# A change to a kernel

A Trainium2 kernel in raw Bass. Each change is traced through the code before it is run; then its result is given, and at the end why.

## The inputs

From the reference program:

~~~python
kernel_name = 'mk_flamingo_gated_d4_seqx_r8_c74a87'
~~~

The reference program's inputs, by name, type and shape:

~~~text
x: float32 [16, 128, 256]
ctx_2048: float32 [16, 128, 256]
mask_BxS2_bk0: bool [16, 128]
g_xattn: float32 [4]
g_ffn: float32 [4]
L0_xattn_decay: float32 []
L0_xattn_W_in: float32 [256, 256]
L0_xattn_b_in: float32 [256]
L0_xattn_W_out: float32 [256, 256]
L0_xattn_b_out: float32 [256]
L0_xattn_gamma: float32 [256]
L0_xattn_beta: float32 [256]
L0_ffn_weight: float32 [256, 256]
L0_ffn_scale_weight: float32 [256]
L0_ffn_bias: float32 [256]
L1_ffn_router_w: float32 [16, 256]
L1_ffn_w_gate: float32 [16, 256, 176]
L1_ffn_w_up: float32 [16, 256, 176]
L1_ffn_w_down: float32 [16, 176, 256]
L1_ffn_sh_gate: float32 [256, 704]
L1_ffn_sh_up: float32 [256, 704]
L1_ffn_sh_down: float32 [704, 256]
L1_ffn_sh_gate_w: float32 [256, 1]
L2_xattn_Wq: float32 [256, 256]
L2_xattn_Wk: float32 [256, 256]
L2_xattn_Wv: float32 [256, 256]
L2_ffn_wa: float32 [256, 16]
L2_ffn_rg: float32 [16, 256, 128]
L2_ffn_rgb: float32 [16, 128]
L2_ffn_rw1: float32 [16, 256, 128]
L2_ffn_rb1: float32 [16, 128]
L2_ffn_rw2: float32 [16, 128, 256]
L2_ffn_rb2: float32 [16, 256]
L2_ffn_sg: float32 [2, 256, 128]
L2_ffn_sgb: float32 [2, 128]
L2_ffn_sw1: float32 [2, 256, 128]
L2_ffn_sb1: float32 [2, 128]
L2_ffn_sw2: float32 [2, 128, 256]
L2_ffn_sb2: float32 [2, 256]
L3_xattn_gamma: float32 []
L3_ffn_gate_weight: float32 [16, 256]
L3_ffn_expert_bias: float32 [16]
L3_ffn_gate_proj: float32 [16, 128, 256]
L3_ffn_up_proj: float32 [16, 128, 256]
L3_ffn_down_proj: float32 [16, 256, 128]
L3_ffn_shared_gate: float32 [128, 256]
L3_ffn_shared_up: float32 [128, 256]
L3_ffn_shared_down: float32 [256, 128]
~~~

## The kernel

This version passes the check below. Parts that the changes do not touch are left out, as marked.

~~~python
from contextlib import ExitStack
import concourse.bass as bass
from concourse import mybir
F32 = mybir.dt.float32
BF16 = mybir.dt.bfloat16
I32 = mybir.dt.int32
U8 = mybir.dt.uint8
ALU = mybir.AluOpType
ACT = mybir.ActivationFunctionType
AX = mybir.AxisListType
ds = bass.ds
P = 128
NB = 16
D = 256
C = D // P
# ... lines 16 to 28 left out
class Chain:
    def __init__(self, eng, sem, base=0):
        self.eng, self.sem, self.base, self.n = eng, sem, base, 0
    def __call__(self, ins):
        ins.then_inc(self.sem, 1)
        self.n += 1
        self.eng.wait_ge(self.sem, self.base + self.n)
        return ins
def flat(ap):
    return ap.rearrange("p a b -> p (a b)")
class At:
    def __init__(self, k, j=None, steps=NB // 2 - 1):
        self.k, self.j, self.steps = k, j, steps
        self.u = k % 2
    def count(self, each, plus=0):
        if self.j is None:
            return self.k * each + plus
        return self.j * (2 * each) + (self.k * each + plus)
    def of(self, view):
        view = view[:]
        if self.j is None:
            return view[:, self.k:self.k + 1]
        lo = self.k - self.k % 2
        dims = "abcd"[:len(view.shape) - 2]
        pairs = view[:, lo:lo + 2 * self.steps].rearrange(f"p (j u) {' '.join(dims)} -> p j u {' '.join(dims)}", u=2)
        return pairs[:, ds(self.j, 1), self.k % 2]
# ... lines 55 to 62 left out
def each_batch(eng, body):
    body(None, At(0), At(1))
    with eng.Fori(0, NB // 2 - 1) as j:
        body(At(0, j), At(1, j), At(2, j))
        body(At(1, j), At(2, j), At(3, j))
    body(At(NB - 2), At(NB - 1), None)
def each_batch_far(eng, body):
    steps = NB // 2 - 2
# ... lines 71 to 80 left out
def _build(nc, io, top):
    def sb(name, shape, dt=F32, at=None):
        return (at or top).enter_context(nc.sbuf_tensor(name, shape, dt))
    WEIGHTS = 20 * (C * 2 * 176 + 2 * D)
    bank = [top.enter_context(nc.psum_tensor(f"bank{i}", [P, 512], F32)) for i in range(8)]
    x = sb("x", [P, NB, D])
    xn = sb("xn", [P, NB, D])
    ctx = sb("ctx", [P, NB, D])
    ctxT = sb("ctxT", [P, NB, C, P])
    weights = sb("weights", [P, WEIGHTS])
    ident = sb("ident", [P, P])
    ones = sb("ones", [P, P])
    neg_half = sb("neg_half", [P, 64])
    stats = sb("stats", [P, NB, 6])
    var = sb("var", [P, 2, NB])
    nmean = sb("nmean", [P, NB])
    rstd = sb("rstd", [P, NB])
    comb = sb("comb", [P, NB, 20])
    xs = sb("xs", [P, 2, D])
    xT = sb("xT", [P, 2, C, P])
    pack = sb("pack", [P, sum(n for _, n in PACKED)])
    small, at = {"mask": sb("mask", [P, NB, P], U8), "l2_b2": sb("l2_b2", [18, D])}, 0
    for k, n in PACKED:
        view = pack[:, at:at + n]
        small[k] = view.rearrange("p (c n) -> p c n", c=C) if k in CHUNKED else view
# ... lines 106 to 116 left out
    tg_x = sb("tg_x", [P, 4])
    tg_f = sb("tg_f", [P, 4])
    NCH, CH = 6, 18 * 256 // 6
    x_loaded, ctx_loaded, ctxT_loaded, pack_loaded, rest_loaded = (
        top.enter_context(nc.semaphore(n)) for n in ("x_loaded", "ctx_loaded", "ctxT_loaded", "pack_loaded",
# ... lines 122 to 133 left out
        gu, dn, _ = moe_views(layer)
# ... lines 135 to 139 left out
        space, at, limit = (pack, [begin], end) if layer == 1 else (weights, [18 * (C * 2 * 128 + D)], WEIGHTS)
        def carve(shape):
            n = 1
            for k in shape[1:]:
                n *= k
            view = space[0:shape[0], at[0]:at[0] + n]
            at[0] += n
            assert at[0] <= limit
            if len(shape) > 2:
                names = "abcd"[:len(shape) - 1]
                view = view.rearrange(f"p ({' '.join(names)}) -> p {' '.join(names)}",
                                      **{k: v for k, v in zip(names, shape[1:])})
            return view
# ... lines 153 to 202 left out
    def norm_tile(out, src, t):
        return nc.vector.tensor_scalar(out, t.of(src).rearrange("p a d -> p (a d)"),
                                       t.of(nmean[:]), t.of(rstd[:]), ALU.add, ALU.mult)
# ... lines 206 to 209 left out
                sem(n) for n in ("own", "pe", "e", "summed", "cw", "sumT", "inT"))
            fin = [[sem(f"{n}{i}") for n in ("fin", "var", "rstd")] for i in range(2)]
# ... lines 212 to 315 left out
                sem(n) for n in ("normed", "turned", "xT", "y", "own", "added", "w", "fin", "var", "rstd"))
# ... lines 317 to 324 left out
                def turn(t):
                    pe.wait_ge(normed, t.count(1, 1))
                    for c in range(C):
                        last = nc.tensor.transpose(bank[t.u][:, c * P:(c + 1) * P], xs[:, t.u, c * P:(c + 1) * P],
                                                   ident[:])
                    last.then_inc(turned, 1)
# ... lines 331 to 347 left out
                def body(prev, t, nxt, far):
                    act.wait_ge(turned, t.count(1, 1))
                    nc.scalar.copy(flat(xT[:, t.u]), bank[t.u][:, 0:D]).then_inc(xT_ready, 1)
# ... lines 351 to 373 left out
    def masked_attention():
        with ExitStack() as st:
            sem = lambda n: st.enter_context(nc.semaphore(f"l1a_{n}"))
            (normed, turned, xT_ready, s_ready, shift_ready, exp_ready, e_turned, eT_ready, y_ready, own,
             added, *fin) = (sem(n) for n in ("normed", "turned", "xT", "s", "shift", "exp", "et", "eT", "y", "own",
                                              "added", "fin", "var", "rstd"))
# ... lines 380 to 382 left out
            total = sb("total", [P, 2], F32, st)
# ... lines 384 to 386 left out
            eT = sb("eT", [P, 2, P], F32, st)
# ... lines 388 to 391 left out
            def _(sp):
                rows = slots_in.rearrange("(t p) d -> p t d", p=P)
# ... lines 394 to 400 left out
            def _(pe):
                pe.wait_ge(ctxT_loaded, 16)
                def scores(b):
                    pe.wait_ge(normed, b.count(1, 1))
                    for c in range(C):
                        last = nc.tensor.transpose(bank[b.u][:, c * P:(c + 1) * P], xs[:, b.u, c * P:(c + 1) * P],
                                                   ident[:])
                    last.then_inc(turned, 1)
                    pe.wait_ge(xT_ready, b.count(1, 1))
                    for c in range(C):
                        last = nc.tensor.matmul(bank[2 + b.u][:, 0:P], xT[:, b.u, c, :], flat(b.of(ctxT)[:, :, c, :]),
                                                start=(c == 0), stop=(c == C - 1))
                    last.then_inc(s_ready, 1)
                def body(prev, b, nxt, far):
                    if prev is None:
                        scores(b)
                    if nxt:
                        scores(nxt)
                    pe.wait_ge(exp_ready, b.count(1, 1))
                    nc.tensor.transpose(bank[4 + b.u][:, 0:P], e[:, b.u, :], ident[:]).then_inc(e_turned, 1)
                    pe.wait_ge(eT_ready, b.count(1, 1))
                    nc.tensor.matmul(bank[6 + b.u][:, 0:D], eT[:, b.u, :], flat(b.of(ctx)), start=True,
                                     stop=True).then_inc(y_ready, 1)
                each_batch_far(pe, body)
            @block.scalar
            def _(act):
                def copy(b):
                    act.wait_ge(turned, b.count(1, 1))
                    nc.scalar.copy(flat(xT[:, b.u]), bank[b.u][:, 0:D]).then_inc(xT_ready, 1)
                def body(prev, b, nxt, far):
                    if prev is None:
                        copy(b)
                    if nxt:
                        copy(nxt)
                    act.wait_ge(shift_ready, b.count(1, 1))
                    nc.scalar.activation(e[:, b.u, :], score[:, b.u, :], ACT.Exp, bias=shift[:, b.u:b.u + 1],
                                         accum_out=total[:, b.u:b.u + 1]).then_inc(exp_ready, 1)
                each_batch_far(act, body)
            @block.vector
            def _(dve):
# ... lines 441 to 445 left out
                def masked(b, base):
                    step = Chain(dve, own, base)
                    mk = flat(b.of(mask))
# ... lines 449 to 456 left out
                def body(prev, b, nxt, far):
# ... lines 458 to 468 left out
                    at = 10 if nxt else 6
# ... lines 470 to 480 left out
    def many_heads():
        H, HD, W = 32, 8, 8 * 9
        carve = carver()
        with ExitStack() as st:
            sem = lambda n: st.enter_context(nc.semaphore(f"l2a_{n}"))
# ... lines 486 to 488 left out
                sem(n) for n in ("normed", "cs", "turned", "xT", "p", "sq", "sum", "pow", "v", "qk", "qkt", "k",
                                 "q", "s", "e", "pv", "pvT", "back", "o", "added", "own", "mk", "fin", "var", "rstd"))
# ... lines 491 to 498 left out
            rowmask = carve([P, 4])
            v = [carve([P, H * (W + HD + 1)]) for _ in range(2)]
            e = carve([P, 2, 4, P])
            inv = carve([P, H])
            o = carve([P, H, HD])
            block = st.enter_context(nc.Block())
            PROJ, Q_T, S, PV = (bank[1], bank[5]), bank[2], bank[3:5], bank[6:8]
# ... lines 506 to 510 left out
            def _(pool):
                nc.gpsimd.memset(rowmask[:], 1.0).then_inc(mask_ready, 1)
                for i in range(2):
                    nc.gpsimd.memset(v[i][:], 0.0).then_inc(mask_ready, 1)
                pool.wait_ge(mask_ready, 3)
                for i in range(2):
                    nc.gpsimd.memset(own_columns[i][:, :, HD], 1.0).then_inc(mask_ready, 1)
                pool.wait_ge(mask_ready, 5)
                for g in range(4):
                    rm = rowmask[32 * g:32 * g + 32]
                    nc.gpsimd.affine_select(out=rm, in_=rm, compare_op=ALU.is_ge, fill=0.0, base=0,
                                            pattern=[[-HD, 4]], channel_multiplier=1).then_inc(mask_ready, 1)
                pool.wait_ge(mask_ready, 9)
                for g in range(4):
                    rm = rowmask[32 * g:32 * g + 32]
                    nc.gpsimd.affine_select(out=rm, in_=rm, compare_op=ALU.is_ge, fill=0.0, base=HD - 1,
                                            pattern=[[HD, 4]], channel_multiplier=-1).then_inc(mask_ready, 1)
                pool.wait_ge(mask_ready, 13)
                finish_pool(pool, *fin[1:])
                def roots(b, free):
                    if free is not None:
                        pool.wait_ge(qk_turned, free)
                    nc.gpsimd.tensor_copy(cT[:, b.u].rearrange("p c m -> p (c m)"),
                                          b.of(ctxT).rearrange("p a c m -> p (a c m)")).then_inc(c_staged, 1)
                    pool.wait_ge(sum_ready, b.count(1, 1))
                    nc.gpsimd.tensor_tensor(rn[:], ss[:], neg_half[:], ALU.pow).then_inc(pow_done, 1)
                def body(prev, b, nxt, far):
                    if prev is None:
                        roots(b, None)
                        roots(nxt, None)
                    if far:
                        roots(far, b.count(1, 1))
                each_batch_far(pool, body)
            @block.tensor
            def _(pe):
                def turn(b):
                    pe.wait_ge(normed, b.count(1, 1))
                    for c in range(C):
                        last = nc.tensor.transpose(bank[0][:, c * P:(c + 1) * P], xs[:, b.u, c * P:(c + 1) * P],
                                                   ident[:])
                    last.then_inc(turned, 1)
                def product(out, lhs, w):
                    for c in range(C):
                        last = nc.tensor.matmul(out, lhs[:, c, :], small[w][:, c, :], start=(c == 0),
# ... lines 555 to 561 left out
                def turn_qk(b):
                    product(bank[0][:, D:2 * D], cT[:, b.u], "l2_wv")
                    pe.wait_ge(qk_ready, b.count(1, 1))
                    for i, out in enumerate((Q_T, bank[0])):
                        for c in range(C):
                            last = nc.tensor.transpose(out[:, c * P:(c + 1) * P], qk[:, i, c * P:(c + 1) * P], ident[:])
                    last.then_inc(qk_turned, 1)
                def turn_back(b):
                    pe.wait_ge(pvT_ready, b.count(1, 1))
                    for t in range(4):
                        last = nc.tensor.transpose(PV[b.u][:, t * W:(t + 1) * W], pvT[0:W, t * P:(t + 1) * P],
                                                   ident[0:W, 0:W])
                    last.then_inc(turned_back, 1)
                def body(prev, b, nxt, far):
# ... lines 576 to 581 left out
                    for n in range(8 + 1):
                        if n < 8:
                            c, g = divmod(n, 4)
                            rows = slice(32 * g, 32 * g + 32)
                            if n == 0:
                                pe.wait_ge(q_spread, b.count(2, 2))
                                pe.wait_ge(k_ready, b.count(1, 1))
                            nc.tensor.matmul(S[n % 2][:], kT[rows, b.u, c, :],
                                             qm[b.u][rows, c].rearrange("p j q -> p (j q)"), start=True, stop=True,
                                             tile_position=(32 * g, 0)).then_inc(s_ready, 1)
                        if n >= 1:
                            m = n - 1
                            pe.wait_ge(e_ready, b.count(8, m + 1))
                            if m == 0:
                                pe.wait_ge(v_ready, b.count(1, 1))
                            for j in range(4):
                                t, i = divmod(4 * m + j, 8)
                                at = t * 8 * (W + HD + 1) + i * W
                                last = nc.tensor.matmul(PV[b.u][0:W, t * P:(t + 1) * P], v[b.u][:, at:at + W],
                                                        e[:, m % 2, j, :], start=(i == 0), stop=(i == 7))
                            last.then_inc(pv_done, 1)
                        if n == 1 and far:
                            turn(far)
                        if n == 2 and far:
                            project(far)
                        if n == 2 and prev:
                            turn_back(prev)
                        if n == 5 and nxt:
                            turn_qk(nxt)
                    if nxt is None:
                        turn_back(b)
                each_batch_far(pe, body)
            @block.scalar
            def _(act):
                def copy_x(b):
                    act.wait_ge(turned, b.count(1, 1))
                    nc.scalar.copy(flat(xT[:, 0]), bank[0][:, 0:D]).then_inc(xT_ready, 1)
# ... lines 619 to 621 left out
                def copy_v_k(b):
                    act.wait_ge(qk_turned, b.count(1, 1))
                    nc.scalar.copy(own_columns[b.u][:, :, 0:HD],
                                   bank[0][:, D:2 * D].rearrange("p (h d) -> p h d", h=H)).then_inc(v_ready, 1)
                    nc.scalar.copy(flat(kT[:, b.u]), bank[0][:, 0:D]).then_inc(k_ready, 1)
                def copy_sums(b):
                    act.wait_ge(pv_done, b.count(8, 8))
                    nc.scalar.copy(pvT[0:W, :], PV[b.u][0:W, :]).then_inc(pvT_ready, 1)
                act.wait_ge(mask_ready, 5)
                def body(prev, b, nxt, far):
                    if prev is None:
# ... lines 633 to 638 left out
                    for n in range(8):
                        act.wait_ge(s_ready, b.count(8, n + 1))
                        nc.scalar.activation(e[:, n % 2].rearrange("p j q -> p (j q)"), S[n % 2][:], ACT.Exp,
                                             scale=HD ** -0.5).then_inc(e_ready, 1)
# ... lines 643 to 650 left out
                    if nxt is None:
                        copy_sums(b)
                each_batch_far(act, body)
            @block.vector
            def _(dve):
                finish_vector(dve, *fin)
                dve.wait_ge(mask_ready, 13)
                def norm(b):
                    norm_tile(xs[:, b.u, :], x, b).then_inc(normed, 1)
                def sums(b):
                    dve.wait_ge(squared, b.count(1, 1))
                    nc.vector.tensor_reduce(ss[:], sq.rearrange("p (h d) -> p h d", d=HD), AX.X,
                                            ALU.add).then_inc(own, 1)
                    dve.wait_ge(own, b.count(1, 1))
                    nc.vector.tensor_scalar(ss[:], ss[:], 1.0 / HD, 1e-6, ALU.mult, ALU.add).then_inc(sum_ready, 1)
                def scale(b):
                    dve.wait_ge(pow_done, b.count(1, 1))
                    nc.vector.tensor_tensor(qk.rearrange("p i (h d) -> p (i h) d", h=H),
                                            PROJ[b.u][:].rearrange("p (h d) -> p h d", d=HD),
                                            rn[:].unsqueeze(2).broadcast_to([P, 2 * H, HD]),
                                            ALU.mult).then_inc(qk_ready, 1)
                def spread(b):
                    dve.wait_ge(qk_turned, b.count(1, 1))
                    for c in range(C):
                        nc.vector.tensor_tensor(qm[b.u][:, c],
                                                Q_T[:, c * P:(c + 1) * P].unsqueeze(1).broadcast_to([P, 4, P]),
                                                rowmask[:].unsqueeze(2).broadcast_to([P, 4, P]),
                                                ALU.mult).then_inc(q_spread, 1)
                def finish(b):
                    dve.wait_ge(turned_back, b.count(1, 1))
                    pv = PV[b.u][:, 0:H * (HD + 1)].rearrange("p (h d) -> p h d", h=H)
                    nc.vector.reciprocal(inv[:], pv[:, :, HD]).then_inc(o_ready, 1)
                    dve.wait_ge(o_ready, b.count(2, 1))
                    nc.vector.tensor_tensor(o[:], pv[:, :, 0:HD], inv[:].unsqueeze(2).broadcast_to([P, H, HD]),
                                            ALU.mult).then_inc(o_ready, 1)
                    dve.wait_ge(o_ready, b.count(2, 2))
                    nc.vector.scalar_tensor_tensor(flat(b.of(x)), flat(o[:]), tg_x[:, 2:3], flat(b.of(x)), ALU.mult,
                                                   ALU.add).then_inc(added, 1)
                    dve.wait_ge(added, b.count(1, 1))
                    nc.vector.bn_stats(flat(b.of(stats)), flat(b.of(x)))
                def body(prev, b, nxt, far):
                    if prev is None:
                        norm(b)
                        norm(nxt)
                        sums(b)
                        scale(b)
                        sums(nxt)
                        spread(b)
                    if far:
                        dve.wait_ge(turned, b.count(1, 1))
                        norm(far)
                    if nxt:
                        scale(nxt)
                    if prev:
                        finish(prev)
                    if far:
                        sums(far)
                    if nxt:
                        spread(nxt)
                    if nxt is None:
                        finish(b)
# ... lines 712 to 896 stand in the diff
        router = small[f"l{layer}_router"]
        with ExitStack() as st:
            sem = lambda n: nc.alloc_semaphore(f"r{layer}_{n}")
            turned, xT_ready, l_ready, own, act_done, to_act, taken = (
                sem(n) for n in ("turned", "xT", "l", "own", "act", "ta", "taken"))
            carve = carver(layer)
            lg = carve([P, NB, R])
            prob = carve([P, NB, PAD])
            rep = carve([P, NB, PAD])
            row = carve([P, 3, NB])
            sel = carve([P, NB, NE])
            acc = carve([P, NE, NB])
            go_on = carve([P, NE, NB])
            nt = carve([P, 2, NE])
            before = carve([P, P])
            normed, xn_ready, *fin = (sem(n) for n in ("normed", "xn", "fin", "var", "rstd"))
            sel_ready, counted, tri_ready = (sem(n) for n in ("sel", "counted", "tri"))
            block = st.enter_context(nc.Block())
            @block.gpsimd
            def _(pool):
                nc.gpsimd.memset(before[:], 1.0).then_inc(tri_ready, 1)
                pool.wait_ge(tri_ready, 1)
                nc.gpsimd.affine_select(out=before[:], in_=before[:], compare_op=ALU.is_gt, fill=0.0, base=0,
                                        pattern=[[1, P]], channel_multiplier=-1).then_inc(tri_ready, 1)
                pool.wait_ge(tri_ready, 2)
                finish_pool(pool, *fin[1:])
            @block.tensor
            def _(pe):
                def turn(b):
                    pe.wait_ge(normed, b.count(1, 1))
                    for c in range(C):
                        last = nc.tensor.transpose(bank[b.u][:, c * P:(c + 1) * P], xs[:, b.u, c * P:(c + 1) * P],
                                                   ident[:])
                    last.then_inc(turned, 1)
                def body(prev, b, nxt, far):
                    if prev is None:
                        turn(b)
                    if nxt:
                        turn(nxt)
                    pe.wait_ge(xT_ready, b.count(1, 1))
                    pe.wait_ge(taken, b.count(1, 1))
                    for c in range(C):
                        last = nc.tensor.matmul(bank[2 + b.u][:, 0:R], xT[:, b.u, c, :], router[:, c, :],
                                                start=(c == 0), stop=(c == C - 1))
                    last.then_inc(l_ready, 1)
                each_batch_far(pe, body)
                pe.wait_ge(tri_ready, 2)
                pe.wait_ge(sel_ready, 1)
                nc.tensor.matmul(bank[2][:, 0:D], before[:], flat(sel[:]), start=True, stop=True)
                nc.tensor.matmul(bank[3][:, 0:D], ones[:], sel[:].rearrange("p t e -> p e t"), start=True,
                                 stop=True).then_inc(counted, 1)
            @block.scalar
            def _(act):
                def body(prev, b, nxt, far):
                    act.wait_ge(turned, b.count(1, 1))
                    nc.scalar.copy(flat(xT[:, b.u]), bank[b.u][:, 0:D]).then_inc(xT_ready, 1)
                each_batch_far(act, body)
                act.wait_ge(to_act, 1)
                if layer == 1:
                    nc.scalar.activation(prob[:, :, 0:NE], prob[:, :, 0:NE], ACT.Exp).then_inc(act_done, 1)
# ... lines 957 to 960 left out
            def _(dve):
                bc = lambda a, n=NE: a.unsqueeze(2).broadcast_to([P, NB, n])
                nc.vector.memset(prob[:], FILL).then_inc(own, 1)
                nc.vector.memset(best[:], FILL).then_inc(own, 1)
                finish_vector(dve, *fin)
                dve.sem_inc(taken, 2)
                def body(prev, b, nxt, far):
                    if prev is None:
                        norm_tile(xs[:, 0, :], x, b).then_inc(normed, 1)
                        norm_tile(xs[:, 1, :], x, nxt).then_inc(normed, 1)
                    if far:
                        dve.wait_ge(turned, b.count(1, 1))
                        norm_tile(xs[:, far.u, :], x, far).then_inc(normed, 1)
                    norm_tile(flat(b.of(xn)), x, b).then_inc(xn_ready, 1)
                    dve.wait_ge(l_ready, b.count(1, 1))
                    nc.vector.tensor_copy(flat(b.of(lg)), bank[2 + b.u][:, 0:R]).then_inc(taken, 1)
# ... lines 977 to 979 left out
                dve.wait_ge(own, 2)
                step = Chain(dve, own, 2)
                if layer == 1:
                    step(nc.vector.tensor_reduce(row[:, 0, :], lg[:, :, 0:NE], AX.X, ALU.max))
# ... lines 984 to 986 left out
                    step(nc.vector.tensor_reduce(row[:, 0, :], prob[:, :, 0:NE], AX.X, ALU.add))
                    step(nc.vector.reciprocal(row[:, 0, :], row[:, 0, :]))
                    step(nc.vector.tensor_tensor(prob[:, :, 0:NE], prob[:, :, 0:NE], bc(row[:, 0, :]), ALU.mult))
                    score = prob[:, :, 0:NE]
                else:
# ... lines 992 to 996 left out
                    else:
                        g4 = prob[:, :, 0:NE].rearrange("p t (g i) -> p t g i", g=4)
                        step(nc.vector.tensor_tensor(prob[:, :, 0:NE], score,
                                                     small["l3_ebias"][:].unsqueeze(1).broadcast_to([P, NB, NE]),
# ... lines 1001 to 1030 left out
                for i in range(NB):
                    nc.vector.max(best[:, i, :], prob[:, i, 0:NE]).then_inc(own, 1)
                step.n += NB
                dve.wait_ge(own, 2 + step.n)
                step(nc.vector.memset(best[:, :, m["k"]:8], FILL))
                for i in range(NB):
                    nc.vector.match_replace(rep[:, i, :], best[:, i, :], prob[:, i, :], TAKEN).then_inc(own, 1)
                step.n += NB
                dve.wait_ge(own, 2 + step.n)
# ... lines 1040 to 1108 left out
        step = Chain(pool, own)
# ... lines 1110 to 1120 left out
    def slot_experts(layer):
        m = MOE[layer]
        I, parts = m["I"], m["parts"]
        k, shared, first, routed = shape_of(layer)
        total = first + routed
        gu_w, dn_w, kp = moe_views(layer)
        func = ACT.Gelu if layer == 2 else ACT.Silu
        U = 4 if layer == 1 else 8
        turns = total // U - 1
        with ExitStack() as st:
            sem = lambda n: nc.alloc_semaphore(f"m{layer}_{n}")
# ... lines 1132 to 1146 left out
            GU, HT, Y, XT = bank[0:2], bank[2:4], bank[4:6], bank[6:8]
# ... lines 1148 to 1150 left out
            class Tile:
# ... lines 1152 to 1155 left out
                def there(self):
                    return self.j is not None or 0 <= self.c < total
                def count(self, plus=1):
                    return self.c + plus if self.j is None else self.j * U + (self.c + plus)
                def count_dma(self, plus=1):
                    turn = (self.c // U + plus) * 16
                    return turn if self.j is None else self.j * 16 + turn
                def of(self, view):
                    if self.j is None:
                        return view[:, self.c:self.c + 1]
                    lo = self.c - self.c % U
                    names = " ".join("abcd"[:len(view.shape) - 2])
                    v = view[:, lo:lo + U * turns].rearrange(f"p (j u) {names} -> p j u {names}", u=U)
                    return v[:, ds(self.j, 1), self.c % U]
# ... lines 1170 to 1188 left out
            def _(sp):
# ... lines 1190 to 1196 left out
                rows = slots_in[0:routed * P].rearrange("(j u p) d -> p j u d", p=P, u=U)
# ... lines 1198 to 1202 left out
            def _(pe):
# ... lines 1204 to 1211 left out
                def turn_x(n):
                    pe.wait_ge(loaded[n.c % U], n.count_dma())
                    for c in range(C):
                        last = nc.tensor.transpose(XT[n.c % 2][:, c * P:(c + 1) * P],
                                                   flat(xg[n.c % U])[:, c * P:(c + 1) * P], ident[:])
                    last.then_inc(turned, 1)
                def gate_up(n, e):
                    out = GU[n.c % 2][:, 0:2 * I]
                    pe.wait_ge(xT_ready, n.count())
                    for c in range(C):
                        last = nc.tensor.matmul(out, xT[:, n.c % 2, c, :], flat(gu_w[:, ds(e, 1), c, :]),
# ... lines 1223 to 1271 left out
                def step(n):
                    for part, n in ((copy_x, n), (gate, n - 1), (copy_h, n - 2), (store_y, n - 4)):
                        if n.there():
                            part(n)
# ... lines 1276 to 1290 left out
                def step(n):
                    for part, n in ((hidden, n - 1), (copy_y, n - 3)):
                        if n.there():
                            part(n)
# ... lines 1295 to 1305 left out
            own = sem("own")
# ... lines 1307 to 1315 left out
                    def turn(t):
                        nc.tensor.transpose(CT[t % 2][0:E, 0:P], comb[:, t, 0:E], ident[:]).then_inc(c_turned, 1)
# ... lines 1318 to 1332 left out
            added = sem("added")
# ... lines 1334 to 1404 left out
def kernel(**inputs):
# ... lines 1406 to 1458 left out
    io["slots_in"] = nc.dram_tensor("slots_in", [ROUTED * P, D], F32, kind="Internal").ap()
    io["slots_out"] = nc.dram_tensor("slots_out", [TILES * P, D], F32, kind="Internal").ap()
# ... lines 1461 to 1463 left out
~~~

## The check

Each version is built for the chip and then run in the instruction-level simulator with its race detector on. The run must end, and the outputs must be finite and agree with the reference within bounds. A version can fail by a data race, a semaphore race, a deadlock, NaN or inf, wrong values, a read of memory that it has not written, or a refusal by the build. The simulator fills memory that was never written with NaN and refuses most reads of bytes that still belong to an earlier tile.

## Change 1, to the kernel above

~~~diff
--- before.py
+++ after.py
@@ -712,185 +712,240 @@
                 each_batch_far(dve, body)
     def channel_heads():
         H, HD, L = 8, 16, D
-        scale = HD ** -0.5
-        G, N = 4, 8
+        G, N, AHEAD, SB, TB = 4, 8, 14, 3, 3
         carve = carver()
         with ExitStack() as st:
             sem = lambda n: st.enter_context(nc.semaphore(f"l3a_{n}"))
-            (normed, k_spread, v_ready, s_ready, m_ready, e_ready, e_turned, eT_ready, pv_done, i_ready, o_ready,
-             o_turned, out_ready, added, mask_ready, *fin) = (
-                sem(n) for n in ("normed", "ks", "v", "s", "m", "e", "et", "eT", "pv", "i", "o", "ot", "out", "added",
-                                 "mk", "fin", "var", "rstd"))
+            (factors, normed, k_ready, v_ready, s_ready, m_ready, m_turned, xm_ready, st_ready, e_ready, pv_done,
+             pv_copied, o_turned, i_ready, o_ready, back, added, mask_ready, cleared, own, *fin) = (
+                sem(n) for n in ("f", "normed", "k", "v", "s", "m", "mt", "xm", "st", "e", "pv", "pvc", "ot", "i", "o",
+                                 "back", "added", "mk", "clr", "own", "fin", "var", "rstd"))
+            half = carve([P, 2])
+            minus = carve([P, 2])
+            rs = carve([P, 2, NB])
+            nm = carve([P, 2, NB])
+            xh = [carve([P, 2, L]) for _ in range(2)]
+            xm = [carve([P, 2, L]) for _ in range(2)]
             km = [carve([P, 2, L]) for _ in range(2)]
-            rowmask = carve([P, 2, L])
-            mx = carve([P, 4, 2])
-            e = [carve([P, 2, L]) for _ in range(4)]
-            eT = carve([P, 2, 4, P])
-            v = [carve([P, C, H * (P + HD)]) for _ in range(2)]
-            total = carve([P, 2, 2, H])
-            o = carve([P, 2, H, HD])
-            out = carve([P, L])
+            v = [carve([P, C, G, 2, 32]) for _ in range(2)]
+            peak = [carve([P, 2, 2 * P]) for _ in range(2)]
+            eT = carve([P, N, 2, L])
+            pv = carve([P, 2, L])
+            inv = carve([P, 2, 2 * G])
+            o = carve([P, L])
             gf = carve([P, 1])
             block = st.enter_context(nc.Block())
-            S = (bank[0], bank[1], bank[5], bank[7])
-            PV, E_T, O_T = bank[3:5], bank[2], bank[6]
+            S, ST, PV, T = bank[0:SB], bank[SB:SB + TB], bank[6], bank[7]
+            def steps():
+                for t in range(-AHEAD, N * (NB + 1) + 2):
+                    yield t, t // N, t % N
+            def there(b):
+                return 0 <= b < NB
             @block.sync
             def _(sp):
                 load_experts(sp, 3)
             @block.gpsimd
             def _(pool):
-                nc.gpsimd.memset(rowmask[:], -scale).then_inc(mask_ready, 1)
+                nc.gpsimd.memset(half[:], 1.0).then_inc(mask_ready, 1)
+                nc.gpsimd.memset(minus[:], 0.0).then_inc(mask_ready, 1)
                 for i in range(2):
-                    nc.gpsimd.memset(v[i][:], 0.0).then_inc(mask_ready, 1)
-                pool.wait_ge(mask_ready, 3)
+                    nc.gpsimd.memset(v[i][:], 1.0).then_inc(mask_ready, 1)
+                pool.wait_ge(mask_ready, 4)
                 for g in range(G):
-                    rm = rowmask[32 * g:32 * g + 32]
-                    nc.gpsimd.affine_select(out=rm, in_=rm, compare_op=ALU.is_ge, fill=0.0, base=0,
-                                            pattern=[[-HD, 2], [0, L]], channel_multiplier=1).then_inc(mask_ready, 1)
-                pool.wait_ge(mask_ready, 3 + G)
+                    rows = slice(32 * g, 32 * g + 32)
+                    nc.gpsimd.affine_select(out=half[rows], in_=half[rows], compare_op=ALU.is_ge, fill=0.0, base=0,
+                                            pattern=[[-HD, 2]], channel_multiplier=1).then_inc(mask_ready, 1)
+                    nc.gpsimd.affine_select(out=minus[rows], in_=minus[rows], compare_op=ALU.not_equal, fill=-1.0,
+                                            base=-HD, pattern=[[HD, 2]], channel_multiplier=1).then_inc(mask_ready, 1)
+                pool.wait_ge(mask_ready, 4 + 2 * G)
                 for g in range(G):
-                    rm = rowmask[32 * g:32 * g + 32]
-                    nc.gpsimd.affine_select(out=rm, in_=rm, compare_op=ALU.is_ge, fill=0.0, base=HD - 1,
-                                            pattern=[[HD, 2], [0, L]], channel_multiplier=-1).then_inc(mask_ready, 1)
-                pool.wait_ge(mask_ready, 3 + 2 * G)
+                    rows = slice(32 * g, 32 * g + 32)
+                    nc.gpsimd.affine_select(out=half[rows], in_=half[rows], compare_op=ALU.is_ge, fill=0.0,
+                                            base=HD - 1, pattern=[[HD, 2]], channel_multiplier=-1
+                                            ).then_inc(mask_ready, 1)
+                pool.wait_ge(mask_ready, 4 + 3 * G)
                 finish_pool(pool, *fin[1:])
-                def prep(b, free):
-                    if free is not None:
-                        pool.wait_ge(pv_done, free)
+                def keys(b):
                     for j in range(2):
-                        nc.gpsimd.tensor_tensor(km[b.u][:, j, :], flat(b.of(ctx)), rowmask[:, j, :],
-                                                ALU.mult).then_inc(k_spread, 1)
-                    for c in range(C):
-                        nc.gpsimd.tensor_copy(v[b.u][:, c, :].rearrange("p (h w) -> p h w", h=H)[:, :, 0:HD],
-                                              flat(b.of(ctxT)[:, :, c, :]).rearrange("p (h d) -> p h d", h=H)
+                        nc.gpsimd.tensor_scalar(km[b % 2][:, j, :], ctx[:, b, :], half[:, j:j + 1], minus[:, j:j + 1],
+                                                ALU.mult, ALU.add).then_inc(k_ready, 1)
+                def queries_side(b):
+                    for j in range(2):
+                        nc.gpsimd.tensor_copy(v[b % 2][:, :, :, j, HD * j:HD * j + HD],
+                                              ctxT[:, b].rearrange("p c (g j d) -> p c g j d", g=G, j=2)[:, :, :, j, :]
                                               ).then_inc(v_ready, 1)
-                def body(prev, b, nxt):
-                    if prev is None:
-                        prep(b, None)
-                    if nxt:
-                        prep(nxt, prev and prev.count(N, N))
-                each_batch(pool, body)
+                for b in range(NB):
+                    if b >= 2:
+                        pool.wait_ge(st_ready, N * (b - 1))
+                    keys(b)
+                    if b >= 2:
+                        pool.wait_ge(pv_done, C * (b - 1))
+                    queries_side(b)
             @block.tensor
             def _(pe):
-                def scores(b, n):
-                    qh, g = divmod(n, G)
-                    rows = slice(32 * g, 32 * g + 32)
-                    if n == 0:
-                        pe.wait_ge(normed, b.count(1, 1))
-                        pe.wait_ge(k_spread, b.count(2, 2))
-                        pe.wait_ge(v_ready, b.count(2, 2))
-                    nc.tensor.matmul(S[n % 4][:], xs[rows, b.u, qh * P:(qh + 1) * P],
-                                     km[b.u][rows].rearrange("p j l -> p (j l)"), start=True, stop=True,
-                                     tile_position=(32 * g, 0)).then_inc(s_ready, 1)
-                def turn(b, n):
-                    pe.wait_ge(e_ready, b.count(2 * N, 2 * n + 2))
-                    if not (b.j is None and b.k == 0 and n == 0):
-                        pe.wait_ge(eT_ready, b.count(N, n))
+                def turn_peaks(b):
+                    pe.wait_ge(m_ready, N * (b + 1))
+                    if b >= 3:
+                        pe.wait_ge(added, b - 2)
                     for j in range(2):
-                        for c in range(C):
-                            k = j * C + c
-                            last = nc.tensor.transpose(E_T[:, k * P:(k + 1) * P],
-                                                       e[n % 4][:, j, c * P:(c + 1) * P], ident[:])
-                    last.then_inc(e_turned, 1)
-                def values(b, n):
-                    qh, g = divmod(n, G)
-                    pe.wait_ge(eT_ready, b.count(N, n + 1))
+                        for qh in range(2):
+                            last = nc.tensor.transpose(T[:, j * L + qh * P:j * L + (qh + 1) * P],
+                                                       peak[b % 2][:, qh, j * P:(j + 1) * P], ident[:])
+                    last.then_inc(m_turned, 1)
+                def values(b, c):
+                    pe.wait_ge(e_ready, N * b + G * (c + 1))
+                    if c == 0:
+                        pe.wait_ge(v_ready, 2 * (b + 1))
+                        if b:
+                            pe.wait_ge(pv_copied, b)
                     for j in range(2):
-                        h = 2 * g + j
-                        for c in range(C):
-                            last = nc.tensor.matmul(PV[b.u][:, qh * P:(qh + 1) * P], v[b.u][:, c, h * P:(h + 1) * P],
-                                                    eT[:, n % 2, j * C + c, :], start=(h == 0 and c == 0),
-                                                    stop=(h == H - 1 and c == C - 1))
+                        for g in range(G):
+                            last = nc.tensor.matmul(PV[32 * g:32 * g + 32, j * L:(j + 1) * L], v[b % 2][:, c, g, j, :],
+                                                    eT[:, c * G + g, j, :], start=(c == 0 and j == 0),
+                                                    stop=(c == C - 1), skip_group_check=True,
+                                                    tile_position=(0, 32 * g))
                     last.then_inc(pv_done, 1)
+                def turn_values(b):
+                    pe.wait_ge(pv_copied, b + 1)
+                    if there(b + 2):
+                        pe.wait_ge(xm_ready, b + 3)
+                    for j in range(2):
+                        for qh in range(2):
+                            last = nc.tensor.transpose(T[:, j * L + qh * P:j * L + (qh + 1) * P],
+                                                       pv[:, j, qh * P:(qh + 1) * P], ident[:])
+                    last.then_inc(o_turned, 1)
                 def turn_back(b):
-                    pe.wait_ge(o_ready, b.count(1, 1))
+                    pe.wait_ge(o_ready, 2 * (b + 1))
                     for qh in range(2):
-                        last = nc.tensor.transpose(O_T[:, qh * P:(qh + 1) * P],
-                                                   o[:, qh].rearrange("p h d -> p (h d)"), ident[:])
-                    last.then_inc(o_turned, 1)
-                def body(prev, b, nxt):
-                    for n in range(N):
-                        scores(b, n)
-                        if n >= 2:
-                            turn(b, n - 2)
-                        elif prev:
-                            turn(prev, N - 2 + n)
-                        if n >= 3:
-                            values(b, n - 3)
-                        elif prev:
-                            values(prev, N - 3 + n)
-                        if n == 5 and prev:
-                            turn_back(prev)
-                    if nxt is None:
-                        turn(b, N - 2)
-                        values(b, N - 3)
-                        turn(b, N - 1)
-                        values(b, N - 2)
-                        values(b, N - 1)
-                        turn_back(b)
-                each_batch(pe, body)
+                        last = nc.tensor.transpose(T[:, qh * P:(qh + 1) * P], o[:, qh * P:(qh + 1) * P], ident[:])
+                    last.then_inc(back, 1)
+                for t, b, n in steps():
+                    s = t + AHEAD
+                    tiles = []
+                    if s < N * NB:
+                        bs, ns = divmod(s, N)
+                        if ns == 0:
+                            pe.wait_ge(normed, 2 * (bs + 1))
+                        if s >= SB:
+                            pe.wait_ge(m_ready, s - SB + 1)
+                    if there(b):
+                        if n == 0:
+                            pe.wait_ge(xm_ready, b + 1)
+                            pe.wait_ge(k_ready, 2 * (b + 1))
+                        if t >= TB:
+                            pe.wait_ge(e_ready, t - TB + 1)
+                    for j in range(2):
+                        if s < N * NB:
+                            qh, g = divmod(ns, G)
+                            rows = slice(32 * g, 32 * g + 32)
+                            last = nc.tensor.matmul(S[s % SB][:, j * L:(j + 1) * L],
+                                                    xh[bs % 2][rows, j, qh * P:(qh + 1) * P], ctx[rows, bs, :],
+                                                    start=True, stop=True, tile_position=(32 * g, 0))
+                            if j == 1:
+                                last.then_inc(s_ready, 1)
+                        if there(b):
+                            c, g = divmod(n, G)
+                            rows = slice(32 * g, 32 * g + 32)
+                            last = nc.tensor.matmul(ST[t % TB][:, j * L:(j + 1) * L],
+                                                    km[b % 2][rows, j, c * P:(c + 1) * P], xm[b % 2][rows, j, :],
+                                                    start=True, stop=True, tile_position=(32 * g, 0))
+                            if j == 1:
+                                last.then_inc(st_ready, 1)
+                    if n == 2 and there(b - 1):
+                        values(b - 1, 1)
+                    if n == 3 and there(b + 1):
+                        turn_peaks(b + 1)
+                    if n == 5 and there(b - 1):
+                        turn_values(b - 1)
+                    if n == 6 and there(b):
+                        values(b, 0)
+                    if n == 7 and there(b - 1):
+                        turn_back(b - 1)
             @block.scalar
             def _(act):
-                def body(prev, b, nxt):
-                    for n in range(N):
-                        qh, g = divmod(n, G)
-                        act.wait_ge(m_ready, b.count(N, n + 1))
-                        for j in range(2):
-                            nc.scalar.activation(e[n % 4][:, j, :], S[n % 4][:, j * L:(j + 1) * L], ACT.Exp,
-                                                 bias=mx[:, n % 4, j:j + 1], scale=-1.0,
-                                                 accum_out=total[:, b.u, qh, 2 * g + j:2 * g + j + 1]
-                                                 ).then_inc(e_ready, 1)
-                each_batch(act, body)
+                def norm(b):
+                    for j in range(2):
+                        nc.scalar.activation(xh[b % 2][:, j, :], x[:, b, :], ACT.Identity, bias=nm[:, j, b:b + 1],
+                                             scale=rs[:, j, b:b + 1]).then_inc(normed, 1)
+                act.wait_ge(factors, 1)
+                norm(0)
+                norm(1)
+                for t, b, n in steps():
+                    if there(b):
+                        act.wait_ge(st_ready, t + 1)
+                        if b and n % G == 0:
+                            act.wait_ge(pv_done, C * (b - 1) + n // G + 1)
+                        nc.scalar.activation(eT[:, n].rearrange("p j q -> p (j q)"), ST[t % TB][:], ACT.Exp,
+                                             scale=HD ** -0.5).then_inc(e_ready, 1)
+                    if n == 3 and there(b - 1):
+                        act.wait_ge(pv_done, C * b)
+                        if b >= 2:
+                            act.wait_ge(o_turned, b - 1)
+                        nc.scalar.copy(pv[:].rearrange("p j q -> p (j q)"), PV[:]).then_inc(pv_copied, 1)
+                    if n == 6 and b + 3 >= 2 and there(b + 3):
+                        act.wait_ge(xm_ready, b + 2)
+                        norm(b + 3)
             @block.vector
             def _(dve):
-                nc.vector.tensor_tensor(gf[:], small["l3_gamma"], tg_x[:, 3:4], ALU.mult)
+                step = Chain(dve, own)
+                step(nc.vector.tensor_tensor(gf[:], small["l3_gamma"], tg_x[:, 3:4], ALU.mult))
+                for i in range(2):
+                    nc.vector.memset(peak[i][:], 0.0).then_inc(cleared, 1)
                 finish_vector(dve, *fin)
-                def extremes(b, n):
-                    dve.wait_ge(s_ready, b.count(N, n + 1))
-                    nc.vector.tensor_reduce(mx[:, n % 4, :], S[n % 4][:].rearrange("p (j l) -> p j l", j=2), AX.X,
-                                            ALU.min).then_inc(m_ready, 1)
-                def copy(b, n):
-                    dve.wait_ge(e_turned, b.count(N, n + 1))
-                    nc.vector.tensor_copy(eT[:, n % 2].rearrange("p a q -> p (a q)"),
-                                          E_T[:]).then_inc(eT_ready, 1)
+                dve.wait_ge(mask_ready, 4 + 3 * G)
+                for j in range(2):
+                    step(nc.vector.tensor_scalar(rs[:, j, :], rstd[:], half[:, j:j + 1], None, ALU.mult))
+                step(nc.vector.tensor_tensor(nm[:, 0, :], rs[:, 0, :], nmean[:], ALU.mult))
+                nc.vector.tensor_tensor(nm[:, 1, :], rs[:, 1, :], nmean[:], ALU.mult).then_inc(factors, 1)
+                dve.wait_ge(cleared, 2)
+                def peaks(s):
+                    b, n = divmod(s, N)
+                    qh, g = divmod(n, G)
+                    dve.wait_ge(s_ready, s + 1)
+                    if n == 0 and b >= 2:
+                        dve.wait_ge(m_turned, b - 1)
+                    at = HD + 32 * g
+                    step_j = P - HD
+                    nc.vector.tensor_reduce(peak[b % 2][:, qh, at:at + step_j + 1:step_j],
+                                            S[s % SB][:].rearrange("p (j l) -> p j l", j=2), AX.X,
+                                            ALU.max).then_inc(m_ready, 1)
+                def put_peaks(b):
+                    dve.wait_ge(m_turned, b + 1)
+                    if b >= 2:
+                        dve.wait_ge(st_ready, N * (b - 1))
+                    nc.vector.tensor_tensor(xm[b % 2][:].rearrange("p j q -> p (j q)"),
+                                            xh[b % 2][:].rearrange("p j q -> p (j q)"), T[:],
+                                            ALU.add).then_inc(xm_ready, 1)
                 def divide(b):
-                    dve.wait_ge(e_ready, b.count(2 * N, 2 * N))
-                    tot = flat(total[:, b.u])
-                    nc.vector.reciprocal(tot, tot).then_inc(i_ready, 1)
-                    dve.wait_ge(i_ready, b.count(1, 1))
-                    nc.vector.tensor_copy(o[:].rearrange("p q h d -> p (q h) d"),
-                                          tot.unsqueeze(2).broadcast_to([P, 2 * H, HD])).then_inc(o_ready, 1)
+                    dve.wait_ge(o_turned, b + 1)
+                    sums = T[:, HD:HD + 2 * (L - HD)].rearrange("p (j s) -> p j s", j=2)[:, :, 0:L - HD:32]
+                    nc.vector.reciprocal(inv[:], sums).then_inc(i_ready, 1)
+                    if b:
+                        dve.wait_ge(back, b)
+                    dve.wait_ge(i_ready, b + 1)
+                    for j in range(2):
+                        own_rows = slice(HD * j, HD * j + HD)
+                        nc.vector.tensor_tensor(
+                            o[:].rearrange("p (k w) -> p k w", w=32)[:, :, own_rows],
+                            T[:, j * L:(j + 1) * L].rearrange("p (k w) -> p k w", w=32)[:, :, own_rows],
+                            inv[:, j].unsqueeze(2).broadcast_to([P, 2 * G, HD]), ALU.mult).then_inc(o_ready, 1)
                 def add(b):
-                    dve.wait_ge(o_turned, b.count(1, 1))
-                    dve.wait_ge(pv_done, b.count(N, N))
-                    nc.vector.tensor_scalar(out[:], PV[b.u][:, 0:L], gf[:, 0:1], None, ALU.mult).then_inc(out_ready, 1)
-                    dve.wait_ge(out_ready, b.count(2, 1))
-                    nc.vector.tensor_tensor(out[:], out[:], O_T[:, 0:L], ALU.mult).then_inc(out_ready, 1)
-                    dve.wait_ge(out_ready, b.count(2, 2))
-                    nc.vector.tensor_tensor(flat(b.of(x)), flat(b.of(x)), out[:], ALU.add).then_inc(added, 1)
-                    dve.wait_ge(added, b.count(1, 1))
-                    nc.vector.bn_stats(flat(b.of(stats)), flat(b.of(x)))
-                def body(prev, b, nxt):
-                    if prev is None:
-                        norm_tile(xs[:, b.u, :], x, b).then_inc(normed, 1)
-                    for n in range(N):
-                        extremes(b, n)
-                        if n >= 2:
-                            copy(b, n - 2)
-                        elif prev:
-                            copy(prev, N - 2 + n)
-                        if prev and n == 3:
-                            divide(prev)
-                        if prev and n == 7:
-                            add(prev)
-                        if nxt and n == 5:
-                            norm_tile(xs[:, nxt.u, :], x, nxt).then_inc(normed, 1)
-                    if nxt is None:
-                        copy(b, N - 2)
-                        copy(b, N - 1)
-                        divide(b)
-                        add(b)
-                each_batch(dve, body)
+                    dve.wait_ge(back, b + 1)
+                    nc.vector.scalar_tensor_tensor(x[:, b, :], T[:, 0:L], gf[:, 0:1], x[:, b, :], ALU.mult,
+                                                   ALU.add).then_inc(added, 1)
+                for t, b, n in steps():
+                    s = t + AHEAD - 1
+                    if n == 0 and there(b - 2):
+                        add(b - 2)
+                    if n == 1 and there(b - 2):
+                        dve.wait_ge(added, b - 1)
+                        nc.vector.bn_stats(stats[:, b - 2, :], x[:, b - 2, :])
+                    if n == 4 and there(b + 1):
+                        put_peaks(b + 1)
+                    if n == 6 and there(b - 1):
+                        divide(b - 1)
+                    if 0 <= s < N * NB:
+                        peaks(s)
     def route(layer):
         m = MOE[layer]
         R = 17 if layer == 1 else 16
~~~

### Trace

1. Diff order.
   - Semaphores: a new set is declared.
   - Carves: half, minus, rs, nm, xh, xm, km, v, peak, eT, pv, inv, o and gf.
   - Banks: S = 0-2, ST = 3-5, PV = 6, T = 7.
   - Pool: builds masks, km and v.
   - PE: scores, transposed scores, peak turn, values, value turn and turn back, scheduled by `steps()` with t from -14 to 137.
   - ACT: writes xh, the exp into eT, and the copy of PV to pv.
   - DVE: factors, peaks, put_peaks, divide and add, with bn_stats.

2. Space. Old carve: 1024+512+8+2048+1024+4608+64+512+256+1 = 10057 floats. New carve: 2+2+32+32+5*1024 (xh, xm, km, v, peak)+4096+512+16+256+1 = 10069. The printed non-layer-1 carver starts at 18*768 = 13824 and WEIGHTS is 24320, so 10496 floats are free. It fits, with 427 floats (1708 bytes) over.

3. Masks. half[p,j] is 1 where the row within its 32-group is in 16j..16j+15. `minus` uses base -16, pattern +16j and channel +p, so it is -1 at row 16 for j=0 and row 0 for j=1, in the opposite half. mask_ready runs 4, 12, 16, and the final wait is 4+3*4 = 16. DVE waits for 16 before reading half. Closed.

4. Peaks. `at = HD + 32 * g` with step 112 gives columns 16+32g and 128+32g. After the turn these are row 16+32g of j=0 and row 32g of j=1, which are exactly the -1 rows of km. The other columns were cleared, and `cleared` reaches 2 before the first reduce. ST is therefore k.q - max, and the exp scale is 0.25. The old form gave the same exponent.

5. Values. v holds 16 value columns and 16 ones per (g,j). For j=0, c=0, `start` clears quadrant g of the whole bank. The Trainium skill's PSUM page says a matmul without first_mm then overwrites clear columns and adds on set ones. So j=1, c=0 overwrites and c=1 accumulates. Each g has its own quadrant. Correct.

6. Divide. `T[:, HD:HD+480]` split as (2, 240) and stepped by 32 gives 16+32k and 256+32k, eight each: the ones-rows. inv is [P,2,8]. The multiply takes columns 16j..16j+15 of each 32. turn_back restores token rows by channels, and add applies gf per token. The only VectorE inputs from PSUM are single tensors. Shapes close.

7. S and ST rotation. PE step s needs m_ready s-2, meaning peaks(s-3), same bank s%3. ST step t needs e_ready t-2, meaning exp(t-3). First trips: t=-14 issues s=0, and DVE reaches peaks(0) at t=-13. Turn_peaks(0) at t=-5 needs m_ready 8; peaks(7) is DVE's t=-6. No cycle.

8. xh, xm, km and v reuse. norm(b+3) waits xm_ready b+2, so xm of b+1 is done. That xm followed m_turned, which followed all scores of b+1. xm of b waits st_ready 8(b-1), covering batch b-2. km uses the same count; v waits pv_done 2(b-1). eT halves wait pv_done 2(b-1)+1 and then +2. All close. pv is rewritten after o_turned b-1 and PV after pv_copied b.

9. Cycle test in a middle group, b=5. PE n=3 turn_peaks(6) waits added 4, meaning add(3), which is DVE's n=0. ACT n=3 copies PV for 4. DVE n=4 put_peaks(6). PE n=5 turn_values(4) waits pv_copied 5 and xm_ready 7. DVE n=6 divide(4), PE n=7 turn_back(4) waits o_ready 10. Each wait is met by an earlier item. No deadlock.

10. Question: is bank 7 protected between its three uses in every group? Middle: turn_peaks(B) waits added B-2, the read of T by add(B-3), whose turn_back was the previous write. turn_values(B) waits xm_ready B+3, the read of put_peaks(B+2). turn_back(B) waits o_ready 2(B+1). All three are closed while peaks remain.

11. Last trips: turn_peaks(16) does not exist. In group 15, PE runs turn_values(14) at n=5. Its waits are `pe.wait_ge(pv_copied, b + 1)` = 15 and, with `there(16)` false, nothing else. The previous reader of T is add(13), DVE's group 15, n=0:
    - it waits back 14, which is PE's turn_back(13) at group 14, n=7;
    - it reads T[:, 0:256];
    - the only signal after that read is added = 14.

12. Can another chain carry that read to PE before t=125? PE in group 15:
    - xm_ready 16 is from put_peaks(15), DVE group 14 n=4, earlier than add(13);
    - k_ready is from Pool, which in its batch loop waits only on PE counts;
    - e_ready is from ACT, which waits on st_ready and pv_done;
    - m_ready is not waited for, because s = t+14 is at least 134, beyond 128;
    - pv_copied 15 is from ACT after pv_done 30 and o_turned 14, both from PE;
    - the last norm on ACT was batch 15, in group 12.
    
    No increment from DVE after add(13) is met. o_ready 30 is waited for only by turn_back(14), after turn_values(14).

13. The same gap recurs in group 16. add(14) reads T after back 15, and turn_values(15) writes all 512 columns of T after only pv_copied 16. Both accesses are to bank 7 on all quadrants, a VectorE read against a TensorE write. The skill's PSUM page calls simultaneous access to one bank and quadrant a collision. The PE work between turn_back(13) and turn_values(14) makes real overlap unlikely, so values may survive, but nothing orders the pair.

14. Weighing. Layout, arithmetic, space and liveness close. The fault met first is the unordered pair add(13) against turn_values(14), absent in the middle groups and always present in the tail. The forecast is that the race detector reports a data race on bank 7.

Verdict before the run: it fails with a data race (chance of passing: 12 in 100).

### Result

The version failed with a data race.

~~~text
PsumBankConflict: PSUM bank conflict (core 0): PE WRITE(bank7) and the earlier DVE READ(bank7) both use PSUM bank 7, partitions 0-31, and nothing orders them: the earlier instruction is DVE instruction #1810 and engine PE is only synchronized with DVE instructions through #1809.
Prior Instruction I-9391 : DVE TensorScalarPtr wait:S[l3a_back]>=14 out=[dt.float32@x_set+3328:[[4096, 128], [1, 256]]] in=[dt.float32@bank7_set:[[512, 128], [1, 256]], dt.float32@weights_set+23892:[[24320, 128], [1, 1]], dt.float32@x_set+3328:[[4096, 128], [1, 256]]] op0=AluOpType.mult reverse0=False op1=AluOpType.add reverse1=False apply_transpose=False is_tensor_scalar_addr=False is_scalar_tensor_tensor=True is_tensor_tensor_scan=False negate_second_output=False  update:S[l3a_added]++1
Current Instruction I-8491 :  PE Matmult wait:S[l3a_pvc]>=15 out=[dt.float32@bank7_set:[[512, 128], [1, 128]]] in=[dt.float32@ident_set:[[128, 128], [1, 128]], dt.float32@weights_set+23108:[[24320, 128], [1, 128]]] start_tensor_calc=True stop_tensor_calc=True is_transpose=True tile_size=(128, 128) tile_position=(0, 0) 
~~~

## Trying a fix

Steps 11 to 13 found this fault. DVE #1810, with `l3a_back` >= 14, is `add(13)`; the PE transpose, with `l3a_pvc` >= 15, is in `turn_values(14)`. Without `xm_ready`, only `added` >= `b` covers that read; `turn_values(15)` needs the same branch.

~~~diff
--- before.py
+++ after.py
@@ -810,4 +810,6 @@
                     if there(b + 2):
                         pe.wait_ge(xm_ready, b + 3)
+                    else:
+                        pe.wait_ge(added, b)
                     for j in range(2):
                         for qh in range(2):
~~~

For b = 14 and 15 the new wait counts `add(13)` and `add(14)`, the last readers of bank 7 before those writes. Each needs only `back` >= b, raised a group earlier by `turn_back(b - 1)`, so no cycle arises. The next `added` increment needs a later `turn_back(b)`, so it is ordered after the wait. No space changes. The remaining risk is a fault that this early stop hid, in the last groups, in left-out helpers or in the values. Chance of passing: 88 in 100.

The patched version passed the check.

The run confirms that the message is gone, that no second fault hid behind it and that the tail still ends; the patched version was not run on a chip. The patch cures the fault: for batches 14 and 15 it adds just the missing order, the second pair being one that no run tested alone. It gives up only freedom in the tail for `turn_values` to start before the preceding `add`, and keeps the whole change.

## Why change 1 failed

The rule comes from the message: a PE write and an earlier DVE read may not use the same partitions of one PSUM bank without an order between them. The Trainium skill's PSUM page adds that a TensorE write overlapping a VectorE read of one bank and quadrant raises a collision, and that the colliding read mostly gets wrong data.

Up to batch 13 the `xm_ready` wait gave that order, because `put_peaks(b + 2)` follows `add(b - 1)` on the DVE queue. A chip has no such order in the tail either, but whether the two would meet in time was not run.

The trace in hindsight. The forecast was right, by the real cause. Steps 11 and 12 decided it.

Step 2 is false on the old carve: "1024+512+8+2048+1024+4608+64+512+256+1 = 10057". `total` is 2\*2\*8 = 32 and `o` is 2\*8\*16 = 256, so the sum is 9769 floats. Its new sum of 10069 is right: the message puts `gf` at 23892 = 13824 + 10068.

The message confirms the two wait values of step 11, and its #1809 agrees with step 12's finding that no later DVE signal reaches PE. The patched version supports the space, mask and liveness findings in the simulator. Step 13's second pair lacks the same order.

To carry over. When a software-pipelined loop shares one PSUM bank among several uses and a wait is guarded by the existence of a later batch, check in the last batches which wait still covers the previous reader.
